# A change to a kernel

A Trainium2 kernel in raw Bass. Each change is traced through the code before it is run; then its result is given, and at the end why.

## The inputs

From the reference program:

~~~python
kernel_name = 'mk_seq_preln_d1_jaxref_r8_eccf03'
_drawn_inputs = setup_inputs
def setup_inputs(seed: int=0):
    np.random.seed(seed)
    _w = jnp.asarray
    def _L0_attn_setup():
        import jax, jax.numpy as jnp
        import numpy as np
        BATCH, SEQ, HIDDEN = (2, 512, 512)
        HEADS, HEAD_DIM, BLOCK = (32, 128, 32)
        LAYER_IDX, N_LAYERS = (1, 32)
        EPS = 1e-05
        def _decays():
            base = 1.0 / 2.0 ** (8.0 / HEADS)
            exponent = jnp.arange(HEADS, dtype=jnp.float32) + 1.0
            factor = 1.0 - LAYER_IDX / (N_LAYERS - 1 + 1e-05) + 1e-05
            slope = (base ** exponent * factor)[:, None, None]
            r = jnp.arange(BLOCK, dtype=jnp.float32) + 1.0
            q_decay = jnp.exp(-slope * r[:, None])
            k_decay = jnp.exp(-slope * (BLOCK - r)[:, None])
            diff = r[:, None] - r[None, :]
            diag = slope[None] * diff[None, None]
            diag = jnp.where(diag >= 0, -diag, -jnp.inf)
            diag_decay = jnp.exp(diag)
            block_decay = jnp.exp(-slope * BLOCK)
            return (q_decay, k_decay, diag_decay, block_decay)
        key = jax.random.key(seed)
        ks = jax.random.split(key, 5)
        s = 0.02
        return {'hidden_states': jax.random.normal(ks[0], (BATCH, SEQ, HIDDEN), jnp.float32), 'qkv_w': jax.random.normal(ks[1], (3 * HEADS * HEAD_DIM, HIDDEN), jnp.float32) * s, 'out_w': jax.random.normal(ks[2], (HIDDEN, HEADS * HEAD_DIM), jnp.float32) * s, 'gate_w': jax.random.normal(ks[3], (HEADS * HEAD_DIM, HIDDEN), jnp.float32) * s, 'norm_w': jnp.ones((HEADS * HEAD_DIM,), jnp.float32)}
    _L0_attn_in = _L0_attn_setup()
    def _L0_ffn_setup():
        import jax, jax.numpy as jnp
        import numpy as np
        TOP_K = 2
        key = jax.random.key(seed)
        k0, k1, k2 = jax.random.split(key, 3)
        B, S, D, H, E = (4, 256, 512, 512, 8)
        sc = 1.0 / np.sqrt(D).astype(np.float32)
        x = jax.random.normal(k0, (B, S, D), dtype=jnp.float32)
        W_gate = jax.random.normal(k1, (D, E), dtype=jnp.float32) * sc
        b_gate = jnp.zeros((E,), dtype=jnp.float32)
        W_e = jax.random.normal(k2, (E, D, H), dtype=jnp.float32) * sc
        b_e = jnp.zeros((E, H), dtype=jnp.float32)
        return {'x': x, 'W_gate': W_gate, 'b_gate': b_gate, 'W_e': W_e, 'b_e': b_e}
    _L0_ffn_in = _L0_ffn_setup()
    _d = {'L0_attn_hidden_states': _L0_attn_in['hidden_states'], 'L0_attn_qkv_w': _L0_attn_in['qkv_w'], 'L0_attn_out_w': _L0_attn_in['out_w'], 'L0_attn_gate_w': _L0_attn_in['gate_w'], 'L0_attn_norm_w': _L0_attn_in['norm_w'], 'L0_ffn_W_gate': _L0_ffn_in['W_gate'], 'L0_ffn_b_gate': _L0_ffn_in['b_gate'], 'L0_ffn_W_e': _L0_ffn_in['W_e'], 'L0_ffn_b_e': _L0_ffn_in['b_e']}
    _x0 = _d['L0_attn_hidden_states']
    _d['L0_attn_hidden_states'] = jax.random.normal(jax.random.fold_in(jax.random.key(seed), 1), (1, 1024, 512), dtype=_x0.dtype)
    del _x0
    return _d
def setup_inputs(seed=0):
    import zlib
    import numpy as np
    out = dict(_drawn_inputs(seed))
    spreads = {'L0_attn_norm_w': (1.0, 0.2), 'L0_ffn_b_gate': (0.0, 0.1), 'L0_ffn_b_e': (0.0, 0.1)}
    factors = {}
    for name, (base, spread) in spreads.items():
        noise = np.random.default_rng([zlib.crc32(name.encode()), seed]).standard_normal(out[name].shape)
        drawn = base * np.exp(spread * noise) if base else spread * noise
        out[name] = jnp.asarray(drawn.astype(out[name].dtype))
    for name, factor in factors.items():
        out[name] = (out[name] * factor).astype(out[name].dtype)
    return out
~~~

## The kernel

This version passes the check below. Parts that the changes do not touch are left out, as marked.

~~~python
from contextlib import ExitStack
import numpy as np
import concourse.bass as bass
from concourse import mybir
from concourse.alu_op_type import AluOpType as ALU
F32 = mybir.dt.float32
F32R = mybir.dt.float32r
BF16 = mybir.dt.bfloat16
I32 = mybir.dt.int32
ACT = mybir.ActivationFunctionType
AX_X = mybir.AxisListType.X
P = 128
TOKENS, HID = 1024, 512
HEADS, HD = 32, 128
EXPERTS, TOP_K = 8, 2
EPS = 1e-5
TILES = TOKENS // P
HC = HID // P
HALF = TOKENS // 2
WCOLS = 3 * HD + 2 * HD
V0 = 3 * HD
BANKS = 6
ORDER = [("q", 0), ("k", 0), ("q", 1), ("k", 1), ("g", 0), ("g", 1)]
BY_HALF = [("q", 0), ("k", 0), ("g", 0), ("q", 1), ("k", 1), ("g", 1)]
COL = {"q": 0, "k": HD, "g": 2 * HD}
PIECES = BANKS * HC // TILES
MASK, QD, KD, BD, NW = 0, HD, 2 * HD, 2 * HD + 1, 2 * HD + 2
CCOLS = 2 * HD + 3
KVN = TILES - 1
G2 = 2
LAST = HEADS + 1
FIRST = 4
ROW = HID + 4
IDC = HID
SLOT_TILES = (TOP_K * TOKENS + EXPERTS * (P - 1)) // P
AREA = TOKENS
DUMMY = EXPERTS * AREA // P
AHEAD = 7
DUMMIES = SLOT_TILES - TOP_K * TOKENS // P
TRI = 0
KTH = TRI + EXPERTS * EXPERTS
FULL = KTH + TOP_K
SLOT = FULL + EXPERTS
ENDS = SLOT + SLOT_TILES
BASE = ENDS + EXPERTS * EXPERTS
IDS = BASE + EXPERTS
SPARE = IDS + TILES
TURNS = 3
LEAD = SPARE + TURNS
LEADS = (SLOT_TILES + TURNS - 1) // TURNS * TURNS
UPPER = LEAD + LEADS
RCOLS = UPPER + P
LANE = TURNS * P
class Phase:
    def __init__(self, base, reg=None):
        self.base, self.reg, self.half = base, reg, base % 2
    def times(self, n, plus=0):
# ... lines 58 to 70 left out
def layer(nc, x, weights, experts, head_consts, w_gate, b_gate, b_exp, route_consts, out):
    with ExitStack() as ctx:
        def sb(name, shape, dt=F32):
            return ctx.enter_context(nc.sbuf_tensor(name, shape, dt))
        def here():
            return (nc.sbuf_base + 31) // 32 * 32
        def over(name, shape, place, dt=F32):
            return nc.alloc_sbuf_tensor_at(name, shape, dt, offset=place)
        def psum(name):
            return ctx.enter_context(nc.psum_tensor(name, [P, 512], F32))
        def sem(name):
            return ctx.enter_context(nc.semaphore(name))
        early = here()
        xh = sb("xh", [P, HC, TOKENS], F32R)
        xl = sb("xl", [P, HC, TOKENS], F32R)
        wh1, wl1 = (sb(n, [P, HC, WCOLS], F32R) for n in ("wh1", "wl1"))
        qT0, kT0, gT0, qdT0 = (sb(n, [P, TOKENS]) for n in ("qT0", "kT0", "gT0", "qdT0"))
        raw0 = sb("raw0", [P, HC, WCOLS])
        raw1 = sb("raw1", [P, HC, WCOLS])
        at_last = here() - 8 * HD
        qT1, kT1, gT1, qdT1 = (sb(n, [P, TOKENS]) for n in ("qT1", "kT1", "gT1", "qdT1"))
        v = sb("v", [P, TILES, 2 * HD])
        wh0, wl0 = (sb(n, [P, HC, WCOLS], F32R) for n in ("wh0", "wl0"))
        gh = [sb(f"gh{j}", [P, TOKENS], F32R) for j in range(2)]
        gl0 = sb("gl0", [P, TOKENS], F32R)
        at_gl = here()
        gl1 = sb("gl1", [P, TOKENS], F32R)
        gl = [gl0, gl1]
        raw, wh, wl = [raw0, raw1], [wh0, wh1], [wl0, wl1]
        qT, kT, gT, qdT = [qT0, qT1], [kT0, kT1], [gT0, gT1], [qdT0, qdT1]
        xs = sb("xs", [P, TILES, HID])
        at_rows = here()
        yacc = sb("yacc", [P, TILES, ROW])
        cst = [sb(f"cst{j}", [P, CCOLS]) for j in range(2)]
        kn_sb = sb("kn", [P, HD])
        pm_sb = sb("pm", [P, P])
        kv = [sb(f"kv{j}", [P, HD]) for j in range(2)]
        at_sq = here()
        sq = [sb(f"sq{j}", [P, HALF]) for j in range(2)]
        at_gt = here()
        gt = [sb(f"gt{j}", [P, HALF]) for j in range(2)]
        at_sqacc = here()
        sqacc = sb("sqacc", [P, TOKENS])
        ident = sb("ident", [P, P])
        ones = sb("ones", [P, 2])
        stats = sb("stats", [P, TILES, 6])
        mv = sb("mv", [P, TILES, 2])
        var = sb("var", [P, TILES])
        root = sb("root", [P, TILES])
        inv = sb("inv", [P, TILES])
        tmp = sb("tmp", [P, TILES])
        rstd = sb("rstd", [P, TILES])
        rs = sb("rs", [P, TILES])
        negm = sb("negm", [P, TILES])
        blank = sb("blank", [P, ROW])
        at_piece = here()
        piece = sb("piece", [P, HID])
        at_piece_hi = here()
        piece_hi = sb("piece_hi", [P, HID], F32R)
        piece_lo = over("piece_lo", [P, HID], at_piece, F32R)
        wg = sb("wg", [P, HC, EXPERTS])
        bg = sb("bg", [P, EXPERTS])
        rc = sb("rc", [P, RCOLS])
        upper = sb("upper", [P, P], BF16)
        every = sb("every", [P, P], BF16)
        base = sb("base", [P, EXPERTS], BF16)
        sel = sb("sel", [P, TILES, EXPERTS], BF16)
        lg = sb("lg", [P, 2, EXPERTS])
        more = over("more", [P, 2, EXPERTS, EXPERTS], at_piece)
        rank = sb("rank", [P, 2, EXPERTS])
        pick = sb("pick", [P, 2, TOP_K, EXPERTS])
        slots = sb("slots", [P, TILES, TOP_K], I32)
        full = sb("full", [P, EXPERTS, EXPERTS])
        count = sb("count", [P, EXPERTS])
        ends = sb("ends", [P, EXPERTS])
        past = over("past", [P, SLOT_TILES, EXPERTS], at_gt)
        which = sb("which", [P, SLOT_TILES])
        start = sb("start", [P, SLOT_TILES])
        slot_expert = sb("slot_expert", [P, SLOT_TILES], I32)
# ... lines 150 to 155 stand in the diff
        be = over("be", [P, EXPERTS, HID], early)
        we = over("we", [P, EXPERTS, 2, HC * HID], early + 4 * EXPERTS * HID, F32R)
        kv_last = [over(f"kv_last{j}", [P, HD], at_last + 4 * HD * j) for j in range(2)]
        xT = [over("xT0", [P, HC, P], at_sq), over("xT1", [P, HC, P], at_gt)]
        gxh = [over("gxh0", [P, HC, P], at_gl, F32R), over("gxh1", [P, HC, P], at_piece_hi, F32R)]
        gxl = [over("gxl0", [P, HC, P], at_gl + 4 * HC * P, F32R), over("gxl1", [P, HC, P], at_piece, F32R)]
        given = [over(f"given{k}", [P, TILES, HID], early + 4 * EXPERTS * HID + 4 * k * TILES * HID) for k in range(TOP_K)]
        rows = [over(f"rows{j}", [P, ROW], at_rows + 4 * (HID + 8) * j) for j in range(AHEAD)]
        z = gt
        relu = sq + [over(f"relu{j}", [P, HID], at_sqacc + 4 * HID * j) for j in range(2)]
        ps_proj = [psum(f"ps_proj{j}") for j in range(2)]
        ps_vo = psum("ps_vo")
        ps_t = psum("ps_t")
        ps_s = psum("ps_s")
        ps_kv = psum("ps_kv")
        ps_o = [psum(f"ps_o{j}") for j in range(2)]
        ps_out = [ps_vo, ps_proj[0], ps_proj[1], ps_kv]
        ps_x = [ps_o[0], ps_o[1], ps_kv, ps_s]
        ps_lg = [ps_proj[1], ps_proj[1], ps_proj[1], ps_vo]
        slots_at = nc.dram_tensor("slots_at", (DUMMY + DUMMIES, P, ROW), F32).ap()
        pieces_at = [nc.dram_tensor(n, (HEADS, P, HID), F32).ap() for n in ("pieces_hi", "pieces_lo")]
        slot_rows = slots_at.rearrange("n p c -> (n p) c")
        lanes = nc.dram_tensor("lanes", (LANE + TOP_K * TOKENS, HID), F32).ap()
        x_in = [sem(f"x_in{t}") for t in range(TILES)]
        raw_in = [sem(f"raw_in{j}") for j in range(2)]
        cst_in = [sem(f"cst_in{j}") for j in range(2)]
        small_in = sem("small_in")
# ... lines 183 to 225 left out
        x2_ready = sem("x2_ready")
# ... lines 227 to 230 left out
        xT_ready = sem("xT_ready")
        logit_done = sem("logit_done")
        sel_ready = sem("sel_ready")
        place_done = sem("place_done")
        slot_ready = sem("slot_ready")
        scattered = sem("scattered")
        total_done = sem("total_done")
        plan_ready = sem("plan_ready")
        rows_in = [sem(f"rows_in{j}") for j in range(AHEAD)]
        gt_turned = sem("gt_turned")
        gxh_ready = sem("gxh_ready")
        gxl_ready = sem("gxl_ready")
        f_done = sem("f_done")
        z_ready = sem("z_ready")
        relu_ready = sem("relu_ready")
# ... lines 246 to 251 stand in the diff
        sum_ready = sem("sum_ready")
        step = sem("step")
        block = ctx.enter_context(nc.Block())
        G1 = TILES // 2
        GROUPS = TILES // G2
        GA, GB = HEADS - 2, HEADS - 1
        OLD = (HEADS // 2 - 2) * TILES
        PAIRED = OLD + TILES
        SEQ = [(h, s) for k in range(2) for h in (GA, GB) for s in range(k * G1, (k + 1) * G1)]
        SEQ_KV = [(h, s) for h, s in SEQ if s < KVN]
        PRE = 2
        LATE = 6
        ps_y = [ps_proj[0], ps_proj[1], ps_proj[0], ps_proj[1], ps_vo, ps_proj[0], ps_t, ps_kv]
        def chunk(h, s):
            return TILES * GA + SEQ.index((h, s))
# ... lines 267 to 275 left out
        def _(sp):
# ... lines 277 to 282 left out
            sp.dma_start(bg[:, :], b_gate.broadcast_to([P, EXPERTS])).then_inc(small_in, 16)
# ... lines 284 to 286 left out
            for k in range(DUMMIES):
                sp.dma_start(slots_at[DUMMY + k], blank[:, :]).then_inc(blanked, 16)
            def phase(g):
                attend, project, goes_out, before = g.flags()
                j = g.half
                if project:
# ... lines 293 to 300 left out
                    for k in range(2):
                        sp.dma_start(slots_at[g.times(2, k)], blank[:, :]).then_inc(blanked, 16)
# ... lines 303 to 314 left out
                return we[:, e, k, :].bitcast(F32).rearrange("p (c h) -> p c h", c=HC), pieces_at[k][HC * e:HC * (e + 1)].rearrange("c p h -> p c h")
            def expert(e):
                for k in range(2):
                    sp.dma_start(*weight(k, e)).then_inc(we_in[e], 16)
            sp.wait_ge(proj_done, BANKS * HEADS)
            sp.wait_ge(piece_sent, 32 * HEADS)
            sp.dma_start(be[:, :, :].rearrange("p e h -> p (e h)"),
                         b_exp.broadcast_to([P, EXPERTS * HID])).then_inc(be_in, 16)
            expert(0)
            sp.wait_ge(y_done, PAIRED)
            expert(1)
            sp.wait_ge(o_done, half(GA, 1) + 1)
            sp.wait_ge(gt_ready, half(GA, 1) + 1)
            expert(2)
            expert(3)
            sp.wait_ge(o_done, 2 * HEADS)
# ... lines 331 to 345 stand in the diff
            for n in range(AHEAD, SLOT_TILES):
                if n == AHEAD + 5:
                    for e in range(LATE, EXPERTS):
                        sp.wait_ge(we_in[e], 32)
                        sp.sem_inc(at_hand, 1)
                at = nc.sync.value_load(slot_tile[0:1, n:n + 1], min_val=0, max_val=DUMMY + DUMMIES - 1)
                sp.wait_ge(gt_turned, n - AHEAD + 1)
                sp.wait_ge(goes_ready, n - AHEAD + 1)
                sp.dma_start(rows[n % AHEAD][:, :], slots_at[at]).then_inc(rows_in[n % AHEAD], 16)
            sp.wait_ge(order_ready, 2)
            firsts = [nc.sync.value_load(first_lane[0:1, j:j + 1], min_val=16 * 2, max_val=16 * landed(SLOT_TILES - 1))
                      for j in range(TURNS)]
            for j in range(TURNS):
                sp.wait_ge(f_added[j], firsts[j])
            for k in range(2):
                sp.dma_start(given[0][:, k * G1:(k + 1) * G1, :],
                             lanes[LANE + TOKENS + k * HALF:LANE + TOKENS + (k + 1) * HALF, :].rearrange(
                                 "(t p) h -> p t h", p=P)).then_inc(first_in, 16)
            for n in range(SLOT_TILES - TURNS, SLOT_TILES):
# ... lines 365 to 372 left out
        def _(pool):
            nc.gpsimd.memset(ident[:, :], 0.0).then_inc(ident_made, 1)
            pool.wait_ge(ident_made, 1)
            nc.gpsimd.affine_select(out=ident[:, :], in_=ident[:, :], compare_op=ALU.not_equal, fill=1.0,
# ... lines 377 to 379 left out
            nc.gpsimd.memset(blank[:, :], 0.0).then_inc(blank_made, 1)
            for c in range(HC):
                pool.wait_ge(w_hi[0], c + 1)
                nc.gpsimd.tensor_tensor(wl[0][:, c, :], raw[0][:, c, :], wh[0][:, c, :].bitcast(F32),
                                        ALU.subtract).then_inc(w_lo[0], 1)
# ... lines 385 to 393 left out
            def add_squares(g, head, k):
# ... lines 395 to 397 left out
                nc.gpsimd.tensor_tensor(sqacc[:, cols], sqacc[:, cols], sq[k][:, :], ALU.add).then_inc(sq_added, 1)
            def phase(g):
# ... lines 400 to 403 left out
                if project:
                    pool.wait_ge(cst_in[j], g.pair(16, 16))
                    for k in range(2):
                        pool.wait_ge(proj_ready, g.times(BANKS, 2 * k + 1))
                        cols = slice(k * HALF, (k + 1) * HALF)
                        nc.gpsimd.tensor_tensor(
                            qdT[j][:, cols].rearrange("p (c i) -> p c i", i=P),
                            qT[j][:, cols].rearrange("p (c i) -> p c i", i=P),
                            cst[j][:, QD:QD + P].unsqueeze(1).broadcast_to([P, HALF // P, P]),
                            ALU.mult).then_inc(qd_ready, 1)
                if attend:
                    add_squares(g, -1, 0)
                if project:
                    pool.wait_ge(piece_hi_ready, g.times(1, 1))
                    nc.gpsimd.tensor_tensor(piece_lo[:, :], piece[:, :], piece_hi[:, :].bitcast(F32),
                                            ALU.subtract).then_inc(piece_lo_ready, 1)
# ... lines 420 to 425 left out
            def last_squares(h, k):
# ... lines 427 to 429 left out
                nc.gpsimd.tensor_tensor(sqacc[:, cols], sqacc[:, cols], sq[k][:, :], ALU.add).then_inc(sq_added, 1)
            def last_decayed(k):
                pool.wait_ge(proj_ready, bank("q", k))
                cols = slice(k * HALF, (k + 1) * HALF)
                nc.gpsimd.tensor_tensor(
                    qdT[1][:, cols].rearrange("p (c i) -> p c i", i=P),
                    qT[1][:, cols].rearrange("p (c i) -> p c i", i=P),
                    cst[1][:, QD:QD + P].unsqueeze(1).broadcast_to([P, HALF // P, P]),
                    ALU.mult).then_inc(qd_ready, 1)
            last_squares(GA - 1, 1)
            pool.wait_ge(cst_in[1], 16 * HEADS // 2)
            last_decayed(0)
            pool.wait_ge(piece_hi_ready, HEADS)
            nc.gpsimd.tensor_tensor(piece_lo[:, :], piece[:, :], piece_hi[:, :].bitcast(F32),
                                    ALU.subtract).then_inc(piece_lo_ready, 1)
            last_squares(GA, 0)
            last_decayed(1)
            last_squares(GB, 0)
            last_squares(GA, 1)
# ... lines 449 to 454 stand in the diff
                for k in range(TOP_K):
# ... lines 456 to 461 stand in the diff
                pool.wait_ge(goes_ready, n + 1)
                pool.wait_ge(relu_ready, n + 1)
                nc.gpsimd.indirect_dma_start(
                    lanes, bass.IndirectOffsetOnAxis(ap=goes_to[:, n:n + 1], axis=0),
                    relu[n % 4][:, :], None).then_inc(f_added[n % TURNS], 16)
            for n in range(SLOT_TILES):
                give_rows(n)
        @block.scalar
        def _(act):
            def roots(cols, count):
                act.wait_ge(var_ready, count)
                nc.scalar.activation(root[:, cols], var[:, cols], ACT.Sqrt).then_inc(root_ready, 1)
            def x_hi(n):
                t = n % TILES
                act.wait_ge(xt_done, n + 1)
                nc.scalar.activation(xh[:, :, t * P:(t + 1) * P],
# ... lines 478 to 481 left out
            def phase(g):
# ... lines 483 to 494 left out
                for s in range(TILES):
                    if attend:
                        if s == 0:
                            act.wait_ge(cst_in[prev], g.pair(16, 16 * j))
                        if s < KVN:
                            act.wait_ge(t_done, g.times(KVN, s + 1 - KVN))
                            nc.scalar.activation(kn_sb[:, :], ps_t[:, 0:HD], ACT.Copy,
# ... lines 502 to 520 left out
                    if project:
                        for b, (what, th) in enumerate(ORDER):
# ... lines 523 to 536 left out
                    if s % 2 == 0:
                        if s == 0:
# ... lines 539 to 541 left out
                            elif before:
# ... lines 543 to 565 left out
            def keys(h, s):
# ... lines 567 to 569 left out
                nc.scalar.activation(kn_sb[:, :], ps_t[:, 0:HD], ACT.Copy,
# ... lines 571 to 592 left out
            def x2_norm(m):
                act.wait_ge(norm_ready, m + 1)
                for t in range(m * G2, (m + 1) * G2):
                    nc.scalar.activation(yacc[:, t, 0:HID], xs[:, t, :], ACT.Identity, bias=negm[:, t:t + 1],
# ... lines 597 to 664 left out
            def weigh(n):
# ... lines 666 to 668 left out
                nc.scalar.activation(relu[n % 4][:, :], z[n % 2][:, :], ACT.Relu,
                                     scale=1.0 / TOP_K).then_inc(relu_ready, 1)
            gathered_hi(0)
            for n in range(SLOT_TILES):
                if n + 1 < SLOT_TILES:
# ... lines 674 to 676 left out
            weigh(SLOT_TILES - 1)
        @block.vector
        def _(dve):
            links = [0]
            def link(ins):
                links[0] += 1
                ins.then_inc(step, 1)
                dve.wait_ge(step, links[0])
            def inverse_root(cols, count, dst, times=1.0):
                dve.wait_ge(root_ready, count)
                link(nc.vector.reciprocal(inv[:, cols], root[:, cols]))
                link(nc.vector.tensor_tensor(tmp[:, cols], inv[:, cols], inv[:, cols], ALU.mult))
                link(nc.vector.scalar_tensor_tensor(tmp[:, cols], tmp[:, cols], -0.5 * times, var[:, cols],
                                                    ALU.mult, ALU.mult))
                return nc.vector.scalar_tensor_tensor(dst[:, cols], tmp[:, cols], 1.5 * times, inv[:, cols],
                                                      ALU.add, ALU.mult)
            def norm_stats(t):
                link(nc.vector.bn_stats(stats[:, t, :], xs[:, t, :]))
                link(nc.vector.bn_aggr(mv[:, t, :], stats[:, t, :]))
            def variances(cols):
                nc.vector.tensor_scalar(var[:, cols], mv[:, cols, 1], EPS, None, ALU.add).then_inc(var_ready, 1)
            def normalise(cols, count):
                link(inverse_root(cols, count, rstd))
                for t in range(cols.start, cols.stop):
                    nc.vector.tensor_scalar(yacc[:, t, 0:HID], xs[:, t, :], mv[:, t, 0:1], rstd[:, t:t + 1],
                                            ALU.subtract, ALU.mult).then_inc(xn_ready, 1)
            def x_lo(n):
# ... lines 704 to 706 left out
                nc.vector.tensor_tensor(xl[:, :, cols], ps_x[n % G1][:, :].rearrange("p (c i) -> p c i", i=P),
                                        xh[:, :, cols].bitcast(F32), ALU.subtract).then_inc(xl_ready, 1)
            def w_lo_chunk(j, c, count, cols=WCOLS):
                dve.wait_ge(w_hi[j], count)
                nc.vector.tensor_tensor(wl[j][:, c, 0:cols], raw[j][:, c, 0:cols],
                                        wh[j][:, c, 0:cols].bitcast(F32), ALU.subtract).then_inc(w_lo[j], 1)
            def phase(g):
# ... lines 714 to 716 left out
                def gated(head, k):
# ... lines 718 to 720 left out
                    nc.vector.scalar_tensor_tensor(gt[k][:, :], gT[m][:, k * HALF:(k + 1) * HALF], 1.0,
                                                   ps_o[k][:, :], ALU.add, ALU.mult).then_inc(gt_ready, 1)
                def gated_lo(head, k):
# ... lines 724 to 726 left out
                    nc.vector.scalar_tensor_tensor(gl[m][:, cols], gt[k][:, :], cst[m][:, NW:NW + 1],
                                                   gh[m][:, cols].bitcast(F32),
                                                   ALU.mult, ALU.subtract).then_inc(gl_ready, 1)
                def add_y(t):
# ... lines 731 to 733 left out
                    nc.vector.tensor_tensor(yacc[:, t, 0:HID], yacc[:, t, 0:HID], ps_vo[:, :], ALU.add).then_inc(y_added, 1)
                for s in range(TILES):
                    if attend:
# ... lines 737 to 739 left out
                        nc.vector.tensor_tensor(pm_sb[:, :], ps_s[:, 0:P], cst[prev][:, MASK:MASK + P],
                                                ALU.mult).then_inc(pm_ready, 1)
# ... lines 742 to 751 left out
                    if attend and s < KVN:
# ... lines 753 to 755 left out
                        else:
                            dve.wait_ge(kv_ready, g.times(KVN, s - KVN))
                            nc.vector.scalar_tensor_tensor(kv[(s + 1) % 2][:, :], kv[s % 2][:, :],
                                                           cst[prev][:, BD:BD + 1], ps_kv[:, 0:HD],
                                                           ALU.mult, ALU.add).then_inc(kv_ready, 1)
# ... lines 761 to 788 left out
            def weighted(h, s):
# ... lines 790 to 792 left out
                nc.vector.tensor_tensor(pm_sb[:, :], ps_s[:, 0:P], cst[h - GA][:, MASK:MASK + P],
                                        ALU.mult).then_inc(pm_ready, 1)
            def state(h, s):
# ... lines 796 to 799 left out
                else:
                    dve.wait_ge(kv_ready, chunk_kv(h, s - 1) + 1)
                    nc.vector.scalar_tensor_tensor(held[(s + 1) % 2][:, :], held[s % 2][:, :],
                                                   cst[h - GA][:, BD:BD + 1], ps_kv[:, 0:HD],
                                                   ALU.mult, ALU.add).then_inc(kv_ready, 1)
            def last_gated(h, k):
# ... lines 806 to 808 left out
                nc.vector.scalar_tensor_tensor(gt[k][:, :], gT[m][:, k * HALF:(k + 1) * HALF], 1.0,
                                               ps_o[k][:, :], ALU.add, ALU.mult).then_inc(gt_ready, 1)
            def last_gated_lo(h, k):
# ... lines 812 to 814 left out
                nc.vector.scalar_tensor_tensor(gl[m][:, cols], gt[k][:, :], cst[m][:, NW:NW + 1],
                                               gh[m][:, cols].bitcast(F32),
                                               ALU.mult, ALU.subtract).then_inc(gl_ready, 1)
            def add_old(t):
                dve.wait_ge(y_done, OLD + t + 1)
                nc.vector.tensor_tensor(yacc[:, t, 0:HID], yacc[:, t, 0:HID], ps_vo[:, :], ALU.add).then_inc(y_added, 1)
            def rms(k):
                cols = slice(k * G1, (k + 1) * G1)
                dve.wait_ge(rms_done, k + 1)
                nc.vector.tensor_scalar(var[:, cols], ps_o[k][:, 0:2 * G1:2], 1.0 / (HEADS * HD), EPS,
                                        ALU.mult, ALU.add).then_inc(var_ready, 1)
                inverse_root(cols, PRE + 1 + 3 * k, rs, 0.5).then_inc(rs_ready, 1)
            def add_new(t):
                dve.wait_ge(y_last, t + 1)
                nc.vector.tensor_tensor(yacc[:, t, 0:HID], yacc[:, t, 0:HID], ps_y[t][:, :], ALU.add).then_inc(y_taken, 1)
            def x2(t):
                dve.wait_ge(rs_ready, t // G1 + 1)
                if t < G1:
                    dve.wait_ge(y_taken, t + 1)
                    total = yacc[:, t, 0:HID]
# ... lines 835 to 837 left out
                nc.vector.scalar_tensor_tensor(xs[:, t, :], total, rs[:, t:t + 1], xs[:, t, :],
                                               ALU.mult, ALU.add).then_inc(x2_ready, 1)
                dve.wait_ge(x2_ready, t + 1)
# ... lines 841 to 843 left out
            def group_norm(m):
                cols = slice(m * G2, (m + 1) * G2)
                link(inverse_root(cols, PRE + 2 + m + (m >= 2), rstd))
                nc.vector.scalar_tensor_tensor(negm[:, cols], mv[:, cols, 0], -1.0, rstd[:, cols],
                                               ALU.mult, ALU.mult).then_inc(norm_ready, 1)
            def choose(m):
# ... lines 850 to 853 left out
                link(nc.vector.tensor_tensor(lg[:, :, :], ps_lg[m][:, 0:G2 * EXPERTS].rearrange("p (t e) -> p t e", t=G2),
                                             bg[:, :].unsqueeze(1).broadcast_to([P, G2, EXPERTS]), ALU.add))
                other = lg[:, :, :].unsqueeze(2).broadcast_to(grid)
                own = lg[:, :, :].unsqueeze(3).broadcast_to(grid)
                lower = rc[:, TRI:TRI + EXPERTS * EXPERTS].rearrange("p (a b) -> p a b", a=EXPERTS)
                link(nc.vector.tensor_tensor(more[:, :, :, :], other, own, ALU.subtract))
                link(nc.vector.tensor_tensor(more[:, :, :, :], more[:, :, :, :],
                                             lower.unsqueeze(1).broadcast_to(grid), ALU.is_ge))
                link(nc.vector.tensor_reduce(rank[:, :, :], more[:, :, :, :], AX_X, ALU.add))
                nc.vector.tensor_scalar(sel[:, m * G2:(m + 1) * G2, :], rank[:, :, :], TOP_K - 0.5, None,
                                        ALU.is_lt).then_inc(sel_ready, 1)
                pairs = [P, G2, TOP_K, EXPERTS]
                kth = rc[:, KTH:KTH + TOP_K].unsqueeze(1).unsqueeze(3).broadcast_to(pairs)
                link(nc.vector.tensor_tensor(pick[:, :, :, :], rank[:, :, :].unsqueeze(2).broadcast_to(pairs), kth,
                                             ALU.is_equal))
            def place(m):
                pairs = [P, G2, TOP_K, EXPERTS]
                dve.wait_ge(place_done, G2 * (m + 1))
                spot = ps_s[:, 0:G2 * EXPERTS].rearrange("p (t e) -> p t e", t=G2).unsqueeze(2).broadcast_to(pairs)
                link(nc.vector.tensor_tensor(pick[:, :, :, :], pick[:, :, :, :], spot, ALU.mult))
                with nc.allow_low_precision(reason="sums of one whole number below 2 ** 13 and zeros"):
                    nc.vector.tensor_reduce(slots[:, m * G2:(m + 1) * G2, :], pick[:, :, :, :], AX_X,
                                            ALU.add).then_inc(slot_ready, 1)
                dve.wait_ge(slot_ready, 2 * m + 1)
                dve.wait_ge(ids_made, 1)
                nc.vector.tensor_tensor(yacc[:, m * G2:(m + 1) * G2, IDC + 1], slots[:, m * G2:(m + 1) * G2, 0],
                                        slots[:, m * G2:(m + 1) * G2, 1], ALU.max).then_inc(slot_ready, 1)
            def plan():
                grid = [P, EXPERTS, EXPERTS]
                dve.wait_ge(total_done, 1)
                link(nc.vector.tensor_tensor(full[:, :, :], ps_proj[0][:, 0:EXPERTS].unsqueeze(2).broadcast_to(grid),
                                             rc[:, FULL:FULL + EXPERTS].unsqueeze(1).broadcast_to(grid), ALU.is_gt))
                link(nc.vector.tensor_reduce(count[:, :], full[:, :, :], AX_X, ALU.add))
# ... lines 887 to 907 stand in the diff
                                            ALU.add).then_inc(order_ready, 1)
            def gathered_lo(n):
                dve.wait_ge(gxh_ready, n + 1)
                if n >= 2:
                    dve.wait_ge(f_done, n - 1)
                nc.vector.tensor_tensor(gxl[n % 2][:, :, :], ps_o[n % 2][:, :].rearrange("p (c i) -> p c i", i=P),
                                        gxh[n % 2][:, :, :].bitcast(F32), ALU.subtract).then_inc(gxl_ready, 1)
                if n == 0:
                    dve.wait_ge(order_ready, 2)
                link(nc.vector.tensor_scalar(lower[:, n:n + 1], rows[n % AHEAD][:, IDC + 1:IDC + 2], edge[:, n:n + 1],
                                             float(TOKENS), ALU.is_ge, ALU.mult))
                nc.vector.scalar_tensor_tensor(goes_to[:, n:n + 1], rows[n % AHEAD][:, IDC:IDC + 1],
                                               rc[:, SPARE + n % TURNS:SPARE + n % TURNS + 1],
                                               lower[:, n:n + 1], ALU.max, ALU.add).then_inc(goes_ready, 1)
            def add_bias(n):
                e = nc.vector.value_load(slot_expert[0:1, n:n + 1], min_val=0, max_val=EXPERTS - 1)
# ... lines 924 to 926 left out
                nc.vector.tensor_tensor(z[n % 2][:, :], ps_out[n % 4][:, :], be[:, e, :], ALU.add).then_inc(z_ready, 1)
# ... lines 928 to 949 left out
            nc.vector.tensor_tensor(wl[0][:, :, V0:], raw[0][:, :, V0:], wh[0][:, :, V0:].bitcast(F32),
                                    ALU.subtract).then_inc(w_lo[0], 1)
# ... lines 952 to 990 left out
            last_gated_lo(GB, 1)
            choose(0)
            rms(1)
            x2(4)
            place(0)
            x2(5)
            group_var(2)
            x2(6)
            group_norm(2)
            choose(1)
            x2(7)
            group_var(3)
            place(1)
            group_norm(3)
            choose(2)
            place(2)
# ... lines 1007 to 1013 stand in the diff
                if n >= 1:
                    add_bias(n - 1)
                if n + 1 < SLOT_TILES:
                    gathered_lo(n + 1)
            add_bias(SLOT_TILES - 1)
            dve.wait_ge(first_in, 2 * 16)
            for t in range(TILES):
                nc.vector.tensor_tensor(xs[:, t, :], xs[:, t, :], given[0][:, t, :], ALU.add).then_inc(first_added, 1)
            for t in range(TILES):
                dve.wait_ge(first_added, t + 1)
                dve.wait_ge(second_in[t], 16)
                nc.vector.tensor_tensor(xs[:, t, :], xs[:, t, :], given[1][:, t, :], ALU.add).then_inc(sum_ready, 1)
        @block.tensor
        def _(pe):
            def three(ps, stat, mov, first, last):
# ... lines 1029 to 1031 left out
            def transpose_x(n):
# ... lines 1033 to 1036 left out
                for c in range(HC):
                    last = nc.tensor.transpose(ps_x[n % G1][:, c * P:(c + 1) * P],
                                               yacc[:, t, c * P:(c + 1) * P], ident[:, :])
                last.then_inc(xt_done, 1)
            def phase(g):
# ... lines 1042 to 1044 left out
                def scores(s):
                    cols = slice(s * P, (s + 1) * P)
                    if s < KVN:
                        need(pe, kn_ready, g.times(KVN, s - KVN))
                        nc.tensor.transpose(ps_t[:, 0:HD], kT[prev][:, cols], ident[:, :]).then_inc(t_done, 1)
# ... lines 1050 to 1133 left out
            def scores(h, s):
# ... lines 1135 to 1138 left out
                if s < KVN:
                    pe.wait_ge(kn_ready, chunk_kv(h, s))
                    nc.tensor.transpose(ps_t[:, 0:HD], kT[j][:, cols], ident[:, :]).then_inc(t_done, 1)
# ... lines 1142 to 1196 left out
            def base_tile(t):
# ... lines 1198 to 1205 left out
                nc.tensor.matmul(ps_y[t][:, :], ident[:, :], yacc[:, t, 0:HID], start=True, stop=False)
# ... lines 1207 to 1226 left out
            def turn_x2(t):
# ... lines 1228 to 1230 left out
                elif t == G1 + 1:
# ... lines 1232 to 1234 left out
                for c in range(HC):
                    last = nc.tensor.transpose(ps_o[t % 2 if t >= G1 else 0][:, c * P:(c + 1) * P],
                                               yacc[:, t, c * P:(c + 1) * P], ident[:, :])
                last.then_inc(xt_done, 1)
            def logits(t):
# ... lines 1240 to 1246 left out
                if t == 6:
                    pe.wait_ge(x2_ready, 5)
# ... lines 1249 to 1253 left out
            def place(t):
                m = t // G2
                if t == 0:
                    pe.wait_ge(bits_ready, 3)
                    pe.wait_ge(pm_ready, TILES * HEADS)
                if m >= 1:
                    pe.wait_ge(slot_ready, 2 * m)
                pe.wait_ge(sel_ready, m + 1)
                spot = ps_s[:, t % G2 * EXPERTS:(t % G2 + 1) * EXPERTS]
                nc.tensor.matmul(spot, every[:, :], base[:, :], start=True, stop=False)
                for u in range(t):
                    nc.tensor.matmul(spot, every[:, :], sel[:, u, :], start=False, stop=False)
                nc.tensor.matmul(spot, upper[:, :], sel[:, t, :], start=False, stop=True).then_inc(place_done, 1)
            def totals():
                pe.wait_ge(sel_ready, GROUPS)
                pe.wait_ge(x2_ready, 6)
                for u in range(TILES):
                    last = nc.tensor.matmul(ps_proj[0][:, 0:EXPERTS], every[:, :], sel[:, u, :],
                                            start=u == 0, stop=u == TILES - 1)
                last.then_inc(total_done, 1)
            def keep_warm(n):
                pe.wait_ge(x2_ready, 7)
                for _ in range(n):
                    nc.tensor.matmul(ps_t[:, :], ident[:, :], blank[:, 0:HID], start=True, stop=True)
            def turn_rows(n):
                pe.wait_ge(rows_in[n % AHEAD], 16 * (n // AHEAD + 1))
                if n >= 2:
                    pe.wait_ge(gxl_ready, n - 1)
                else:
                    pe.wait_ge(xT_ready, TILES)
                for c in range(HC):
                    last = nc.tensor.transpose(ps_o[n % 2][:, c * P:(c + 1) * P],
                                               rows[n % AHEAD][:, c * P:(c + 1) * P], ident[:, :])
                last.then_inc(gt_turned, 1)
            def expert_tile(n):
                e = nc.tensor.value_load(slot_expert[0:1, n:n + 1], min_val=0, max_val=EXPERTS - 1)
                if n == 0:
                    pe.wait_ge(x2_ready, TILES)
                    pe.wait_ge(sel_ready, GROUPS)
                pe.wait_ge(at_hand, e + 1)
                if n >= 4:
                    pe.wait_ge(z_ready, n - 3)
                pe.wait_ge(gxl_ready, n + 1)
                for c in range(HC):
                    cols = slice(c * HID, (c + 1) * HID)
# ... lines 1299 to 1341 left out
            logits(0)
            logits(1)
            base_tile(6)
            rms(1)
            new_tile(4)
            place(0)
            place(1)
            turn_x2(2)
            new_tile(5)
            turn_x2(3)
            base_tile(7)
            new_tile(6)
            logits(2)
            logits(3)
            new_tile(7)
            turn_x2(4)
            turn_x2(5)
            place(2)
            place(3)
            keep_warm(1)
            logits(4)
            logits(5)
            turn_x2(6)
            turn_x2(7)
            keep_warm(1)
            place(4)
            place(5)
            logits(6)
            logits(7)
            keep_warm(1)
# ... lines 1372 to 1379 stand in the diff
                    turn_rows(n + 1)
                expert_tile(n)
def head_constants():
    layer_idx, n_layers = 1, 32
    base = 1.0 / 2.0 ** (8.0 / HEADS)
    factor = 1.0 - layer_idx / (n_layers - 1 + 1e-05) + 1e-05
    slope = (base ** (np.arange(HEADS) + 1.0) * factor)[:, None, None]
    r = np.arange(P) + 1.0
    diff = r[None, :] - r[:, None]
    mask = np.where(diff >= 0, np.exp(-slope * np.maximum(diff, 0)), 0.0)
    qd = np.broadcast_to(np.exp(-slope * r), (HEADS, P, P))
    kd = np.exp(-slope * (P - r)[:, None])
    bd = np.broadcast_to(np.exp(-slope * P), (HEADS, P, 1))
    return np.concatenate([mask, qd, kd, bd], axis=2).astype(np.float32)
def landed(n):
    return n // TURNS + 1
def route_constants():
# ... lines 1397 to 1399 left out
    c[:, KTH:FULL] = np.arange(TOP_K)
    c[:, FULL:SLOT] = P * np.arange(EXPERTS)
    c[:, SLOT:ENDS] = np.arange(SLOT_TILES)
    c[:, ENDS:BASE] = np.tril(np.ones((EXPERTS, EXPERTS))).reshape(-1)
    c[0, BASE:IDS] = AREA * np.arange(EXPERTS)
# ... lines 1405 to 1407 left out
    c[:, LEAD:UPPER] = np.where(np.arange(LEADS) < SLOT_TILES, np.arange(LEADS), 2 * SLOT_TILES)
    c[:, UPPER:] = np.triu(np.ones((P, P)), 1)
    return c
def kernel(**inputs):
    import concourse.bacc as bacc
    from concourse.bass_utils import run_bass_kernel_spmd
    a = {k.split("_", 1)[1]: np.asarray(val) for k, val in inputs.items()}
    x = np.ascontiguousarray(a["attn_hidden_states"]).reshape(TOKENS, HID)
    def transposed(w):
        return w.T.reshape(HC, P, -1).transpose(1, 0, 2)
    qkv = a["attn_qkv_w"].reshape(HEADS, 3, HD, HID)
    gate = a["attn_gate_w"].reshape(HEADS, HD, HID)
# ... lines 1420 to 1434 left out
    experts = a["ffn_W_e"].reshape(EXPERTS * HC, P, HID)
# ... lines 1436 to 1438 left out
    arrays = {
        "x": x, "weights": weights, "experts": experts, "head_consts": consts,
        "w_gate": w_gate, "b_gate": a["ffn_b_gate"].reshape(1, EXPERTS),
        "b_exp": a["ffn_b_e"].reshape(1, EXPERTS * HID),
# ... lines 1443 to 1447 left out
    out = nc.dram_tensor("out", (TOKENS, HID), F32, kind="ExternalOutput").ap()
    layer(nc, *aps, out)
    r = run_bass_kernel_spmd(nc, [arrays], core_ids=[0])
    return r.results[0]["out"].reshape(1, TOKENS, HID)
~~~

## The check

Each version is built for the chip and then run in the instruction-level simulator with its race detector on. The run must end, and the outputs must be finite and agree with the reference within bounds. A version can fail by a data race, a semaphore race, a deadlock, NaN or inf, wrong values, a read of memory that it has not written, or a refusal by the build. The simulator fills memory that was never written with NaN and refuses most reads of bytes that still belong to an earlier tile.

## Change 1, to the kernel above

~~~diff
--- before.py
+++ after.py
@@ -150,6 +150,10 @@
         slot_tile = sb("slot_tile", [P, SLOT_TILES], I32)
         leads = sb("leads", [P, LEADS])
         first_lane = sb("first_lane", [P, TURNS], I32)
+        shifted = sb("shifted", [P, EXPERTS])
+        unused = sb("unused", [P, SLOT_TILES])
+        place_of = sb("place_of", [P, SLOT_TILES])
+        needs_rows = sb("needs_rows", [P, AHEAD], I32)
         edge = sb("edge", [P, SLOT_TILES])
         lower = sb("lower", [P, SLOT_TILES])
         goes_to = sb("goes_to", [P, SLOT_TILES], I32)
@@ -246,6 +250,8 @@
         f_added = [sem(f"f_added{j}") for j in range(3)]
         order_ready = sem("order_ready")
         goes_ready = sem("goes_ready")
+        unused_ready = sem("unused_ready")
+        rows_there = sem("rows_there")
         first_in = sem("first_in")
         first_added = sem("first_added")
         second_in = [sem(f"second_in{t}") for t in range(TILES)]
@@ -331,15 +337,17 @@
             sp.wait_ge(gt_ready, 2 * HEADS)
             for e in range(4, LATE):
                 expert(e)
-            sp.wait_ge(plan_ready, 2)
+            sp.wait_ge(plan_ready, 3)
             places = [nc.sync.value_load(slot_tile[0:1, n:n + 1], min_val=0, max_val=DUMMY + DUMMIES - 1)
                       for n in range(AHEAD)]
             for e in range(LATE):
                 sp.wait_ge(we_in[e], 32)
                 sp.sem_inc(at_hand, 1)
-            sp.wait_ge(scattered, 16 * TILES * TOP_K)
             for n in range(AHEAD):
+                there = nc.sync.value_load(needs_rows[0:1, n:n + 1], min_val=1, max_val=2)
+                sp.wait_ge(rows_there, there)
                 sp.dma_start(rows[n][:, :], slots_at[places[n]]).then_inc(rows_in[n], 16)
+            sp.wait_ge(rows_there, 2)
             sp.wait_ge(y_last, TILES)
             for e in range(LATE, EXPERTS):
                 expert(e)
@@ -449,6 +457,7 @@
             last_squares(GB, 1)
             pool.wait_ge(ids_made, 1)
             pool.wait_ge(blanked, 16 * (DUMMY + DUMMIES))
+            pool.sem_inc(rows_there, 1)
             for t in range(TILES):
                 pool.wait_ge(xn_ready, TILES + t + 1)
                 pool.wait_ge(slot_ready, 2 * (t // G2 + 1))
@@ -456,6 +465,8 @@
                     nc.gpsimd.indirect_dma_start(
                         slot_rows, bass.IndirectOffsetOnAxis(ap=slots[:, t, k:k + 1], axis=0),
                         yacc[:, t, :], None).then_inc(scattered, 16)
+            pool.wait_ge(scattered, 16 * TILES * TOP_K)
+            pool.sem_inc(rows_there, 1)
             def give_rows(n):
                 if n >= TURNS:
                     pool.wait_ge(f_added[n % TURNS], 16 * landed(n - TURNS))
@@ -887,21 +898,31 @@
                 upto = rc[:, ENDS:ENDS + EXPERTS * EXPERTS].rearrange("p (a b) -> p a b", a=EXPERTS)
                 link(nc.vector.tensor_tensor(full[:, :, :], upto, count[:, :].unsqueeze(1).broadcast_to(grid), ALU.mult))
                 link(nc.vector.tensor_reduce(ends[:, :], full[:, :, :], AX_X, ALU.add))
+                link(nc.vector.tensor_scalar(shifted[:, :], ends[:, :], ends[:, EXPERTS - 1:], float(SLOT_TILES),
+                                             ALU.subtract, ALU.add))
                 wide = [P, SLOT_TILES, EXPERTS]
                 numbers = rc[:, SLOT:SLOT + SLOT_TILES]
-                link(nc.vector.tensor_tensor(past[:, :, :], ends[:, :].unsqueeze(1).broadcast_to(wide),
+                nc.vector.tensor_scalar(unused[:, :], numbers, ends[:, EXPERTS - 1:], float(SLOT_TILES),
+                                        ALU.add, ALU.is_lt).then_inc(unused_ready, 1)
+                link(nc.vector.tensor_tensor(past[:, :, :], shifted[:, :].unsqueeze(1).broadcast_to(wide),
                                              numbers.unsqueeze(2).broadcast_to(wide), ALU.is_le))
                 link(nc.vector.tensor_reduce(which[:, :], past[:, :, :], AX_X, ALU.add))
-                nc.vector.tensor_scalar(slot_expert[:, :], which[:, :], float(EXPERTS - 1), None,
-                                        ALU.min).then_inc(plan_ready, 1)
+                nc.vector.tensor_copy(slot_expert[:, :], which[:, :]).then_inc(plan_ready, 1)
                 link(nc.vector.tensor_tensor(past[:, :, :], past[:, :, :], count[:, :].unsqueeze(1).broadcast_to(wide), ALU.mult))
                 link(nc.vector.tensor_reduce(start[:, :], past[:, :, :], AX_X, ALU.add))
-                link(nc.vector.scalar_tensor_tensor(which[:, :], which[:, :], float(AREA // P), numbers, ALU.mult, ALU.add))
+                dve.wait_ge(unused_ready, 1)
+                nc.vector.tensor_scalar(needs_rows[:, :], unused[:, 0:AHEAD], -1.0, 2.0, ALU.mult, ALU.add).then_inc(plan_ready, 1)
+                link(nc.vector.tensor_scalar(place_of[:, :], numbers, ends[:, EXPERTS - 1:], -float(SLOT_TILES),
+                                             ALU.add, ALU.add))
+                link(nc.vector.scalar_tensor_tensor(place_of[:, :], unused[:, :], float(DUMMY + DUMMIES), place_of[:, :],
+                                                    ALU.mult, ALU.add))
+                link(nc.vector.scalar_tensor_tensor(which[:, :], which[:, :], float(AREA // P), place_of[:, :],
+                                                    ALU.mult, ALU.add))
                 nc.vector.tensor_tensor(slot_tile[:, :], which[:, :], start[:, :], ALU.subtract).then_inc(plan_ready, 1)
                 nc.vector.tensor_scalar(edge[:, :], slot_expert[:, :], float(AREA), float(AREA),
                                         ALU.mult, ALU.add).then_inc(order_ready, 1)
                 link(nc.vector.tensor_tensor(leads[:, :], rc[:, LEAD:LEAD + LEADS],
-                                             ends[:, EXPERTS - 2:EXPERTS - 1].broadcast_to([P, LEADS]), ALU.is_lt))
+                                             shifted[:, EXPERTS - 2:EXPERTS - 1].broadcast_to([P, LEADS]), ALU.is_lt))
                 link(nc.vector.tensor_scalar(leads[:, :], leads[:, :], 16.0, None, ALU.mult))
                 with nc.allow_low_precision(reason="sums of whole numbers below 2 ** 8"):
                     nc.vector.tensor_reduce(first_lane[:, :], leads[:, :].rearrange("p (a j) -> p j a", j=TURNS), AX_X,
@@ -1007,7 +1028,7 @@
             choose(3)
             place(3)
             plan()
-            dve.wait_ge(plan_ready, 2)
+            dve.wait_ge(plan_ready, 3)
             dve.wait_ge(be_in, 16)
             gathered_lo(0)
             for n in range(SLOT_TILES):
@@ -1372,8 +1393,8 @@
             place(6)
             place(7)
             totals()
-            keep_warm(9)
-            pe.wait_ge(plan_ready, 2)
+            keep_warm(5)
+            pe.wait_ge(plan_ready, 3)
             turn_rows(0)
             for n in range(SLOT_TILES):
                 if n + 1 < SLOT_TILES:
~~~

### Trace

1. The hunks in order.
   - New SBUF tiles: `shifted`, `unused`, `place_of` (F32) and `needs_rows` (I32, AHEAD wide).
   - New semaphores `unused_ready` and `rows_there`.
   - SP: `plan_ready` is awaited at 3. The wait `sp.wait_ge(scattered, 16 * TILES * TOP_K)` is removed. Each of the first AHEAD row loads waits `rows_there` at a register value of 1 or 2, and a wait for 2 follows the loop.
   - Pool: `rows_there` +1 after `blanked`. After the scatters it waits on `scattered` and adds another +1.
   - DVE `plan()`: unused slot tiles move from the end of the order to its start, and `leads` compares with `shifted`.
   - DVE and PE wait `plan_ready` at 3, and `keep_warm(9)` becomes `keep_warm(5)`.

2. Sizes. SLOT_TILES = (2048 + 1016)//128 = 23, DUMMIES = 23 − 16 = 7, DUMMY = 64, AHEAD = 7. The used total T lies in 16..23, so U = 23 − T lies in 0..7. The new tiles take 32 + 92 + 92 + 28 bytes per partition, a small growth.

3. Is the plan arithmetic right? `shifted` = ends − T + 23 = ends + U. `unused[n]` = (n + T < 23), which is n < U.
   - Trip n = 0 with U = 3: every `shifted` is at least 3, so `past` is all 0, `which` = 0 and the expert is 0. `place_of` = 0 − 3 + 71 = 68. That is a dummy tile.
   - Trip n = 2: 2 − 3 + 71 = 70, equal to the `max_val` 70.
   - Trip n = 3: `place_of` = 0, the first real tile.
   - Trip n = 22: `shifted[7]` = 23 is not <= 22, so `which` is at most 7. Dropping the `min` keeps `slot_expert` in range.
   With `start` summing earlier counts, used tiles give 8·e + (n − U) − start, as intended.

4. Are the DVE dependencies closed? `ends` and `shifted` are linked before use. `unused` is written with `unused_ready` and awaited by `dve.wait_ge(unused_ready, 1)` before `needs_rows` and the second `place_of` instruction. `place_of` and `which` are linked. `slot_expert` is read by `edge` after later links. The DVE queue is strict FIFO, and those later completions come after the copy. The operand forms, a [P, 1] F32 scalar with an immediate, match `lower`'s existing instruction. `needs_rows` is 2 − unused, so 1 or 2, within the declared bounds. It is a plain cast to I32, not a reduction.

5. Does `plan_ready` at 3 cover all that is read? Increments come from `slot_expert`, `needs_rows` and `slot_tile`, in that order on one engine. SP, PE and DVE all wait for 3, so every value_load of these three follows its write.

6. Does the order change break `first_lane`? With `shifted[6]` the count includes the unused tiles at the front, and those also increment `f_added`. Expert 7 holds at most 1024 rows, or 8 tiles, so `shifted[6]` is at least 15 and each turn has at least 5 tiles: at least 80 against min 32. The maximum is 16·8 = 128, equal to `16 * landed(22)`. `given[0]` overlays `we` of expert 0, whose tiles all lie before `shifted[6]`. No fault here.

7. What of the unused tiles' computation? Blank rows carry 0 in IDC and IDC + 1. `lower` = (0 >= 1024)·1024 = 0, and `goes_to` takes the spare lane. Expert 0's weights suffice, with `at_hand` at 1. These results land only in spare lanes.

8. Can `rows_there` deadlock or be met ambiguously? Pool alone increments it, once after the 71·16 count of `blanked`, once after the full 256 of `scattered`. SP issued every blank load earlier. The scatters need xn and slot values that do not depend on SP's row loads. SP's wait for 2 therefore ends, and a monotone wait has no competing incrementer.

9. Is the DRAM side of an early row load ordered? For n < U it reads dummy tiles 64..70. Those blanks are covered by `blanked` and then `rows_there` >= 1. The scatters write slots in tiles 0..63 only. The bytes are disjoint.

10. What of the SBUF destination of the early load? `at_rows = here()` stands immediately before `yacc = sb("yacc", [P, TILES, ROW])`, and `rows` is `over(f"rows{j}", [P, ROW], at_rows + 4 * (HID + 8) * j)`. The row buffers therefore lie on `yacc`.
    - `yacc` tile t occupies bytes 2064·t to 2064·(t + 1).
    - `rows[0]` occupies 0..2064, which is all of tile 0.
    - `rows[1]` occupies 2080..4144, which is tile 1 and the start of tile 2.
    - `rows[6]` occupies 12480..14544, which is tile 6 and the start of tile 7.

11. Who still reads those bytes? Each scatter has source `yacc[:, t, :]` and signals only `scattered`. The removed SP wait for 16·8·2 = 256 ordered those reads before the row loads wrote. Now, for n < U, SP waits `rows_there` >= 1, which Pool gives before it issues the first scatter.

12. Could another wait supply the order? `plan_ready` 3 implies `sel_ready` and `slot_ready` from DVE, so the logits' PE reads of `yacc` are past. It implies nothing about Pool's scatter. `slot_ready` lets Pool begin, and no printed instruction on the path to SP waits on `scattered`. The `we_in` waits concern weight loads. The Trainium skill's DMA page states that two DMAs are not ordered by engine or queue and that only the completion semaphore orders them. Here they are also issued by different engines. The wait for 2 after the loop comes too late for the early loads.

13. Does U reach at least 1 on these inputs? U = 0 needs the eight counts, summing to 2048, to waste 896 slots of padding. Counts near 256 per expert take two or three tiles each, so T near 20 and U of about 3 are expected. Then `rows[0]`, `rows[1]` and `rows[2]` are loaded over tiles 0 to 3 with no order against six to eight scatter reads. Even where the timing happens to let the early scatters finish, nothing makes it so.

14. Remaining hunks: fewer `keep_warm` matmuls write only `ps_t`, which carries no later result on the printed path. Loads n >= AHEAD follow the wait for 2, so they are safe.

15. Weighing: plan arithmetic, ranges and semaphore counts hold. The fault is the write of `rows[n]` over `yacc` while scatters may still read it. It is met at the first unused tile and should be reported as a race between the row-load DMA and the scatter DMA. Wrong values would be only its possible consequence. The forecast is a data race, with a small chance left that U is 0 or that an unseen line orders the scatters.

Verdict before the run: it fails with a data race (chance of passing: 9 in 100).

### Result

The version failed with a data race.

~~~text
RaceCondition: Single-core race (core 0)
WRITE(rows0_64) without proper synchronization with prior op READ(yacc) that updates scattered to 32, but this WRITE only waited on scattered >= 0. Both are SDMA packets (numbered per (queue, engine) ring, over the whole run, in the order their producers registered them): prior is packets on SWDGE queue 0 (qPoolDynamic) engines 0,1,2,3,4,5,6,7,8,9,10,11,12,13,14,15 (#1 on engine 0); current is packets on HWDGE queue of SP (qSPDynamicHW) engines 0,1,2,3,4,5,6,7,8,9,10,11,12,13,14,15 (#256 on engine 0): different DMA queues, and nothing but a waited semaphore orders packets across queues. Remedy [cut]
Prior Instruction I-974 :  PL DMACopy out=[dt.float32@slots_at_set:[[516, 9088], [1, 516]]] in=[dt.float32@yacc_set:[[4128, 128], [1, 516]], dt.int32@slots_set+1:[[16, 128], [1, 1]], R[Pool_last_index_972]] queue=qPoolDynamic mode=Copy oob_is_err=True cce_op=AluOpType.bypass single_packet=False ant_dge_precooked=False  update:S[scattered]+=16
Current Instruction I-376 :  SP DMACopy out=[dt.float32@rows0_64_set:[[516, 128], [1, 516]], R64[SP_bcreg0_lo:SP_bcreg0_hi]] in=[dt.float32@slots_at_set:R[SP_tmp_374][[516, 128], [1, 516]], R64[SP_bcreg0_lo:SP_bcreg0_hi]] queue=qSPDynamicHW mode=Copy oob_is_err=True cce_op=AluOpType.bypass single_packet=False ant_dge_precooked=True  update:S[rows_in0]+=16
~~~

## Trying a fix

Steps 10 to 12 found it: the write of `rows0_64` by I-376 overlays `yacc` tile 0, which scatter I-974 reads, and its wait covers `scattered` only at 0. A repair needs completion counts per tile, because one shared count cannot tell which scatters in flight have finished.

~~~diff
--- before.py
+++ after.py
@@ -238,5 +238,5 @@
         place_done = sem("place_done")
         slot_ready = sem("slot_ready")
-        scattered = sem("scattered")
+        scattered = [sem(f"scattered{t}") for t in range(TILES)]
         total_done = sem("total_done")
         plan_ready = sem("plan_ready")
@@ -346,4 +346,6 @@
             for n in range(AHEAD):
                 there = nc.sync.value_load(needs_rows[0:1, n:n + 1], min_val=1, max_val=2)
+                for t in (n, n + 1):
+                    sp.wait_ge(scattered[t], 16 * TOP_K)
                 sp.wait_ge(rows_there, there)
                 sp.dma_start(rows[n][:, :], slots_at[places[n]]).then_inc(rows_in[n], 16)
@@ -465,6 +467,7 @@
                     nc.gpsimd.indirect_dma_start(
                         slot_rows, bass.IndirectOffsetOnAxis(ap=slots[:, t, k:k + 1], axis=0),
-                        yacc[:, t, :], None).then_inc(scattered, 16)
-            pool.wait_ge(scattered, 16 * TILES * TOP_K)
+                        yacc[:, t, :], None).then_inc(scattered[t], 16)
+            for t in range(TILES):
+                pool.wait_ge(scattered[t], 16 * TOP_K)
             pool.sem_inc(rows_there, 1)
             def give_rows(n):
~~~

Buffer `rows[n]` touches only `yacc` tiles n and n + 1, and n + 1 is at most 7. Both scatters of each must now reach 32 before its load, while unused tiles still need not await the remaining scatters. Pool awaits nothing from the row loads, so no cycle appears. Real tiles still wait for `rows_there` at 2. Seven more semaphores, a left-out use of `scattered` or a hidden fault in the new order remain as risks, but small ones. Chance of passing: 83 in 100.

The patched version passed the check.

The run confirms that the eight completion counts satisfy the check; the patched version was not run on a chip. The patch cures the fault: both readers of every overlaid tile finish first. It gives up part of the early start. "tiles n and n + 1" is one too many for `rows[0]`, which lies in tile 0 alone, and by `rows[6]` no "remaining scatters" are left. Counts per tile are also not needed for every repair: one shared count awaited in full, as before the change, orders the same reads, but then no row load starts before all scatters are done. "Pool awaits nothing from the row loads" holds only up to its second `rows_there` increment; the later `give_rows` waits for `goes_ready` and `relu_ready`, which follow from the row loads. That closes no cycle, because those waits come after the increment. The semaphore split and the Pool loop were not tested apart.

## Why change 1 failed

The rule stands in the message: nothing but a waited semaphore orders packets across queues, and the scatter and the row load are on different queues. Before the change, SP's wait for all 256 of the scatters' count protected the overlaid bytes; `rows_there` at 1 speaks only for the blank stores. A chip is exposed too: if the load lands early, blank data replaces token rows not yet scattered (not run).

The trace in hindsight. The forecast was right, and steps 10 to 12 decided it. The recounts hold: 2064 and 2080 bytes, `rows[6]` at 12480 to 14544, 896 padding, 80 and 128 for `first_lane`.

Step 10 is loose on two spans: `rows[1]` starts 16 bytes into tile 1 and `rows[6]` 96 bytes into tile 6, so neither covers its whole tile. Step 8's "blank load" is a store from `blank` to DRAM. Step 12's "the logits' PE reads of `yacc`" rests on the left-out body of `logits`; the printed PE reads of `yacc` are in `transpose_x`, `base_tile` and `turn_x2`. Step 12's rule is too broad: within one ring a later packet's write does come after an earlier packet's read, but these two DMAs are on different queues, so its conclusion stands. Step 7's spare lane rests on left-out constants, and step 13's "T near 20" was an estimate. With two scatters per tile, its "six to eight" reads over tiles 0 to 3 are exactly eight. The result points to at least one unused tile, since a `rows_there` wait of 2 would have carried the full scatter count. The patched version keeps the new order of the plan and passes, which agrees with steps 3 to 6.

To carry over. When a change lets a DMA load start before a wait it used to follow, check what else the destination bytes hold under another name, as well as whether the source is ready. A removed semaphore wait may have been guarding readers of an overlaid buffer.
